# A change to a kernel

A Trainium2 kernel in raw Bass for eight cores. Each change is traced through the code before it is run; then its result is given, and at the end why.

## The inputs

From the reference program:

~~~python
kernel_name = 'mk_adj_preln_d2_adj_r2_20bb8a'
~~~

The reference program's inputs, by name, type and shape, before any split over the cores:

~~~text
x: float32 [8, 1024, 128]
adj: float32 [1024, 1024]
L0_gnn_Ws: float32 [3, 128, 128]
L0_gnn_bias: float32 [128]
L1_gnn_weight_1: float32 [128, 128, 7]
~~~

## The kernel

This version passes the check below. Parts that the changes do not touch are left out, as marked.

~~~python
from contextlib import ExitStack
import concourse.bass as bass
from concourse import mybir
F32 = mybir.dt.float32
F16 = mybir.dt.float16
BF16 = mybir.dt.bfloat16
I32 = mybir.dt.int32
ALU = mybir.AluOpType
ACT = mybir.ActivationFunctionType
AX = mybir.AxisListType
CORES = 8
P = 128
EXPONENT = 0x7F800000
ONE_ULP = 1 << 23
BIAS = 127
LEAST_DEGREE = 2.0 ** -45
PART_LOG = 14
PART = 2.0 ** PART_LOG
H_SCALE = 2.0 ** 11
ROW_ROOT = 32.5
EPS = 1e-5
SCALE_FIELD = 189
BATCHES = ((0, 1), (2,), (3,), (4,), (5,), (6,), (7,), (8,))
def build(nc, x, adj_t, w0, bias, w1, out):
    _, M, F = x.shape
    N = M * P
    HALF = N // 2
    Q = M // 2
    with ExitStack() as ctx:
        def sb(name, shape, dt=F32):
            return ctx.enter_context(nc.sbuf_tensor(name, shape, dt))
        def sem(name):
            return ctx.enter_context(nc.semaphore(name))
        A32 = sb("A32", [P, M, M, P])
        ATh = sb("ATh", [P, M, M, P], F16)
        ATl = sb("ATl", [P, M, M, P], F16)
        AZh = sb("AZh", [P, M, P], F16)
        AZl = sb("AZl", [P, M, P], F16)
        x_in = sb("x_in", [P, M, F])
        xb = sb("xb", [P, M, F])
        xn = sb("xn", [P, M, F])
        x2 = sb("x2", [P, M, F])
        R0 = sb("R0", [P, M, F])
        G = sb("G", [P, M, F])
        HW = sb("HW", [P, M, 2, F])
        HV = sb("HV", [P, M, 4, F])
        XV = sb("XV", [P, M, F])
        R = sb("R", [P, M, F])
# ... lines 49 to 54 left out
        wcat = [sb("w0_in", [P, 3, F]), sb("w1_in", [P, 7, F])]
        NB = [3, 4]
# ... lines 57 to 70 left out
        gmax = sb("gmax", [P, M + 1])
        gmax_bf = gmax[:, :].bitcast(BF16).rearrange("p (m h) -> p m h", h=2)
        gpow, scale, back = (sb(n, [P, M + 1]) for n in "gpow scale back".split())
        root_in, root, positive, rinv0, rinv, d0, d1, d2, dp, dinv, drho, dr2 = (
            sb(n, [P, M]) for n in "root_in root positive rinv0 rinv d0 d1 d2 dp dinv drho dr2".split())
        zw0, zrow1, alpha0, alpha1, ev2, ev3, ev4 = (
            sb(n, [P, M]) for n in "zw0 zrow1 alpha0 alpha1 ev2 ev3 ev4".split())
        squares = sb("squares", [P, 5])
# ... lines 79 to 82 left out
        wscale1, wback1, k0, c1k, dk = (
            sb(n, [P, 1]) for n in "wscale1 wback1 k0 c1k dk".split())
        c0, c0inv, c1, c1inv, c2, c2inv, c3, c3inv, c4, c4inv, grow, growp, growi, q2, q2p, q2i = (
            sb(n, [P, 1]) for n in
            "c0 c0inv c1 c1inv c2 c2inv c3 c3inv c4 c4inv grow growp growi q2 q2p q2i".split())
        def bank(name):
            return ctx.enter_context(nc.psum_tensor(name, [P, 512], F32))
        psY = [bank("psY0"), bank("psY1")]
        psT = [bank("psT0"), bank("psT1")]
        psW = [bank(f"psW{i}") for i in range(4)]
        Y_BANKS = (psY[0], psY[1], psW[0], psW[1], psW[2], psW[3], psT[0], psT[1])
        HW_BANKS = Y_BANKS[Q:]
        deg_ps = psY[0][:, 0:M]
        total_ps = psY[1][:, 0:M + 1]
        f_ps = psY[1][:, M + 1:M + 2]
        x_landed = [sem(f"x_landed{a}") for a in range(2)]
        adj_landed = [sem(f"adj_landed{k}") for k in range(M)]
        (w0_landed, w1_landed, bias_landed, out_landed, consts, ident_made, dve_step, w0_ready, w1_ready,
         gram, gram_max, total, scaled, at_hi, at_lo, at_lo_last, zd_hi, zd_lo,
         ln_var, ln_sd, ln_shift, xn_act, xn_pool, xn_dve, xT_done, hT_hi, hT_lo,
         w_hi, w_lo, w1_scaled, g_done, hw_done, hw_copied, g_copied, degrees, root_in_ready, root_ready, f_col, f_sum, z_scale,
         b_squares, b_roots, b_cols, b_row_ps, b_row, b_bc_ps, b_bound_read,
         z_hi, z_lo, y_done, r_made, r0_done, xb_done, x2_done, hv_ps, hv_copied, xv_made,
         result_made) = (sem(n) for n in """w0_landed w1_landed bias_landed out_landed consts ident_made dve_step w0_ready
         w1_ready gram gram_max total scaled at_hi at_lo at_lo_last zd_hi zd_lo
         ln_var ln_sd ln_shift xn_act xn_pool xn_dve xT_done hT_hi hT_lo
         w_hi w_lo w1_scaled g_done hw_done hw_copied g_copied degrees root_in_ready root_ready f_col f_sum z_scale
         b_squares b_roots b_cols b_row_ps b_row b_bc_ps b_bound_read
         z_hi z_lo y_done r_made r0_done xb_done x2_done hv_ps hv_copied xv_made result_made""".split())
        def half(a):
            return slice(a * HALF, (a + 1) * HALF)
        def node_tile(t):
            return slice(t * P, (t + 1) * P)
        def tiles(a):
            return range(a * Q, (a + 1) * Q)
        def in_bank(t):
            return slice((t % Q) * F, (t % Q + 1) * F)
        def g_tile(t):
            return psW[t // Q][:, in_bank(t)]
        def y_tile(p, t):
            if p == 2:
                return Y_BANKS[Q + t // 2][:, t % 2 * F:(t % 2 + 1) * F]
            return Y_BANKS[t][:, 0:F]
        def slot(r):
            return r + 1
        def batch_of(r):
            return [i for i, b in enumerate(BATCHES) if slot(r) in b][0]
        def y_count(p, t):
            return p * M + t + 1
        def z_ready(p, k):
            return p * M + k + 1
        def r_count(p, t):
            return {0: 0, 2: M, 3: 2 * M}[p] + t + 1
        def upper_half(ap):
            return ap.bitcast(BF16).rearrange("p (i h) -> p i h", h=2)[:, :, 1]
        block = ctx.enter_context(nc.Block())
        @block.sync
        def _(sp):
            def load_block(r):
                sp.dma_start(A32[:, r, :, :].rearrange("p k i -> p (k i)"), adj_t[r]).then_inc(adj_landed[r], 16)
            sp.dma_start(x_in[:, 0:Q, :], x[:, 0:Q, :]).then_inc(x_landed[0], 16)
            sp.dma_start(wcat[0][:, :, :], w0).then_inc(w0_landed, 16)
            sp.dma_start(x_in[:, Q:M, :], x[:, Q:M, :]).then_inc(x_landed[1], 16)
            for r in range(M):
                load_block(r)
            sp.dma_start(wcat[1][:, :, :], w1).then_inc(w1_landed, 16)
            sp.dma_start(bias_b[:, :], bias.partition_broadcast(P)).then_inc(bias_landed, 16)
            for t in range(M):
                sp.wait_ge(result_made, t + 1)
                sp.dma_start(out[t], result[:, t, :]).then_inc(out_landed, 16)
            sp.wait_ge(out_landed, 16 * M)
        @block.gpsimd
        def _(pool):
            nc.gpsimd.memset(ident[:, :], 0.0).then_inc(ident_made, 1)
            pool.wait_ge(ident_made, 1)
            nc.gpsimd.affine_select(out=ident[:, :], in_=ident[:, :], compare_op=ALU.not_equal, fill=1.0, base=0,
                                    pattern=[[-1, P]], channel_multiplier=1).then_inc(ident_made, 1)
            def zero_diagonal(out_ap, in_ap, done):
                nc.gpsimd.affine_select(out=out_ap, in_=in_ap, compare_op=ALU.not_equal, fill=0.0, base=0,
                                        pattern=[[-1, P]], channel_multiplier=1).then_inc(done, 1)
            def zero_hi(r):
                pool.wait_ge(at_hi, r + 1)
                zero_diagonal(AZh[:, r, :], ATh[:, r, r, :], zd_hi)
            def zero_lo(r):
                if r == M - 1:
                    pool.wait_ge(at_lo_last, 1)
                else:
                    pool.wait_ge(at_lo, r + 1)
                zero_diagonal(AZl[:, r, :], ATl[:, r, r, :], zd_lo)
            pool.wait_ge(w0_landed, 16)
            nc.gpsimd.tensor_tensor(wcat[0][:, 1, :], wcat[0][:, 1, :], wcat[0][:, 0, :], ALU.subtract).then_inc(w0_ready, 1)
            pool.wait_ge(w0_ready, 1)
            nc.gpsimd.tensor_scalar(wcat[0][:, 0, :], wcat[0][:, 0, :], 2.0, 1.0, ALU.mult, ALU.mult).then_inc(w0_ready, 1)
            pool.wait_ge(ln_shift, 1)
            for t in tiles(1):
                nc.gpsimd.tensor_scalar(xn[:, t, :], x_in[:, t, :], rstd[:, t:t + 1], shift[:, t:t + 1],
                                        ALU.mult, ALU.add).then_inc(xn_pool, 1)
            for r in range(M):
                zero_hi(r)
                zero_lo(r)
            pool.wait_ge(z_scale, 1)
            pool.wait_ge(w1_landed, 16)
            nc.gpsimd.tensor_tensor(wcat[1][:, 0:3, :], wcat[1][:, 0:3, :], wcat[1][:, 4:7, :], ALU.add).then_inc(w1_ready, 1)
            pool.wait_ge(bias_landed, 16)
            for a in range(2):
                pool.wait_ge(x_landed[a], 16)
                nc.gpsimd.tensor_tensor(xb[:, a * Q:(a + 1) * Q, :], x_in[:, a * Q:(a + 1) * Q, :],
                                        bias_b[:, :].unsqueeze(1).broadcast_to([P, Q, F]), ALU.add).then_inc(xb_done, 1)
            for a in range(2):
                pool.wait_ge(hw_copied, 2 * (a + 1))
# ... lines 193 to 195 left out
            for a in range(2):
                pool.wait_ge(ln_shift, 2 + a)
                t = tiles(a)[3]
                nc.gpsimd.tensor_scalar(xn[:, t, :], x2[:, t, :], rstd[:, t:t + 1], shift[:, t:t + 1],
                                        ALU.mult, ALU.add).then_inc(xn_pool, 1)
            for t in range(M):
                pool.wait_ge(x2_done, t + 1)
# ... lines 203 to 205 left out
        def _(act):
            def deviation(call, s):
                act.wait_ge(ln_var, call + 1)
                nc.scalar.activation(sd[:, s], var[:, s], ACT.Sqrt).then_inc(ln_sd, 1)
            def normalise(call, src, ts):
                act.wait_ge(ln_shift, call + 1)
                for t in ts:
                    nc.scalar.activation(xn[:, t, :], src[:, t, :], ACT.Identity, scale=rstd[:, t:t + 1],
                                         bias=shift[:, t:t + 1]).then_inc(xn_act, 1)
            def adjacency_hi(r):
                act.wait_ge(adj_landed[r], 16)
                act.wait_ge(scaled, batch_of(r) + 1)
                nc.scalar.activation(ATh[:, r, :, :], A32[:, r, :, :], ACT.Copy,
                                     scale=scale[:, slot(r):slot(r) + 1]).then_inc(at_hi, 1)
            def transposed(call, ps):
                act.wait_ge(xT_done, call + 1)
                nc.scalar.activation(hT[:, half(call)], ps[:, :], ACT.Relu, scale=1 / H_SCALE).then_inc(hT_hi, 1)
            def transposed_hi(call, ps):
                act.wait_ge(xT_done, call + 1)
                nc.scalar.activation(hTh[:, half(call % 2)], ps[:, :], ACT.Relu).then_inc(hT_hi, 1)
            def weights_hi():
                act.wait_ge(w1_scaled, 1)
                act.wait_ge(w1_ready, 1)
                nc.scalar.activation(Wh[:, :], wcat[1][:, 0:NB[1], :].rearrange("p k o -> p (k o)"), ACT.Copy,
                                     scale=wscale1[:, :]).then_inc(w_hi, 1)
            def split_hi(p, k, src, s):
                nc.scalar.activation(Zh[p % 2][:, k, :], src, ACT.Copy, scale=s).then_inc(z_hi, 1)
            def hw_to_sbuf(i):
                act.wait_ge(hw_done, i + 1)
                ps = HW_BANKS[i][:, :].rearrange("p (t w f) -> p t w f", t=2, w=2)
                nc.scalar.activation(HW[:, 2 * i:2 * i + 2, :, :], ps, ACT.Copy).then_inc(hw_copied, 1)
            def hv_to_sbuf(t):
                act.wait_ge(hv_ps, t + 1)
                nc.scalar.activation(HV[:, t, :, :].rearrange("p v f -> p (v f)"), psY[t % 2][:, :], ACT.Copy,
                                     scale=wback1[:, :]).then_inc(hv_copied, 1)
            act.wait_ge(consts, 5)
            nc.scalar.activation(first_root[:, :], seed[:, :], ACT.Sqrt)
            act.wait_ge(ident_made, 2)
            nc.scalar.activation(ident_bf[:, :], ident[:, :], ACT.Copy).then_inc(ident_made, 1)
            deviation(0, slice(0, M))
            normalise(0, x_in, tiles(0))
            adjacency_hi(0)
            transposed(0, psW[2])
            adjacency_hi(1)
            transposed(1, psW[3])
            for r in range(2, M):
                adjacency_hi(r)
            for a in range(2):
                act.wait_ge(g_done, (a + 1) * Q)
                nc.scalar.activation(G[:, a * Q:(a + 1) * Q, :].rearrange("p t f -> p (t f)"), psW[a][:, :],
                                     ACT.Copy).then_inc(g_copied, 1)
            act.wait_ge(root_in_ready, 1)
            nc.scalar.activation(root[:, :], root_in[:, :], ACT.Sqrt).then_inc(root_ready, 1)
            act.wait_ge(z_scale, 1)
            for k in range(M):
                act.wait_ge(g_copied, k // Q + 1)
                split_hi(0, k, G[:, k, :], zw0[:, k:k + 1])
            for i in range(Q):
                hw_to_sbuf(i)
            act.wait_ge(b_squares, 1)
            nc.scalar.activation(bcols[:, :], squares[:, :], ACT.Sqrt).then_inc(b_roots, 1)
            act.wait_ge(z_scale, 2)
            for t in range(M):
# ... lines 269 to 271 left out
            deviation(1, slice(0, Q))
            normalise(1, x2, tiles(0)[:1])
            transposed_hi(2, psW[0])
            act.wait_ge(z_scale, 3)
            hv_to_sbuf(0)
# ... lines 277 to 294 left out
        def _(pe):
            def norm_transposes(call, ps):
                for t in tiles(call % 2):
                    last = nc.tensor.transpose(ps[:, in_bank(t)], xn[:, t, :], ident[:, :])
                last.then_inc(xT_done, 1)
            def gram_of(blocks, ps):
                for i, b in enumerate(blocks):
                    last = nc.tensor.matmul(ps, upper_half(b), upper_half(b), start=(i == 0), stop=(i == len(blocks) - 1))
                return last
            def gram_bank(s):
                b = [i for i, batch in enumerate(BATCHES) if s in batch][0]
                i = BATCHES[b].index(s)
                return psT[b % 2][:, i * P:(i + 1) * P]
            def adjacency_gram(r):
                pe.wait_ge(adj_landed[r], 16)
                gram_of([A32[:, r, k, :] for k in range(M)], gram_bank(slot(r))).then_inc(gram, 1)
            def batch_total(b):
                pe.wait_ge(gram_max, b + 1)
                if b > 0:
                    pe.wait_ge(scaled, b)
                s = slice(BATCHES[b][0], BATCHES[b][-1] + 1)
                nc.tensor.matmul(total_ps[:, s], ones_bf[:, :], gmax_bf[:, s, 1], start=True, stop=True).then_inc(total, 1)
            def state_weights(out_ps, t, blocks):
                pe.wait_ge(hT_hi, t // Q + 1)
                return nc.tensor.matmul(out_ps, hT[:, node_tile(t)], wcat[0][:, blocks, :].rearrange("p k o -> p (k o)"),
                                        start=True, stop=True)
            def split_degrees(r):
                pe.wait_ge(at_hi, r + 1)
                pe.wait_ge(at_lo, r + 1)
                others = [k for k in range(M) if k != r]
                for part in (ATh, ATl):
                    for k in others:
                        nc.tensor.matmul(deg_ps[:, r:r + 1], part[:, r, k, :], ones_16[:, :],
                                         start=(part is ATh and k == others[0]), stop=False)
                pe.wait_ge(zd_hi, r + 1)
                nc.tensor.matmul(deg_ps[:, r:r + 1], AZh[:, r, :], ones_16[:, :], start=False, stop=False)
                pe.wait_ge(zd_lo, r + 1)
                nc.tensor.matmul(deg_ps[:, r:r + 1], AZl[:, r, :], ones_16[:, :], start=False, stop=True).then_inc(degrees, 1)
            def keep_clock_up(ps, n):
                for _ in range(n):
                    nc.tensor.matmul(ps[:, :], ident_bf[:, :], idle_src[:, :], start=True, stop=True)
            def first_products(t):
                state_weights(g_tile(t), t, slice(0, 1)).then_inc(g_done, 1)
            def second_products(i):
                for t in (2 * i, 2 * i + 1):
                    last = state_weights(HW_BANKS[i][:, t % 2 * 2 * F:(t % 2 + 1) * 2 * F], t, slice(1, 3))
                last.then_inc(hw_done, 1)
            def adjacency(p, t, k):
                if p < 2 and k == t:
                    return AZh[:, t, :], AZl[:, t, :]
                return ATh[:, t, k, :], ATl[:, t, k, :]
# ... lines 346 to 386 left out
            def hv_products(t):
                if t >= 2:
                    pe.wait_ge(hv_copied, t - 1)
                pe.wait_ge(w_lo, 1)
                pe.wait_ge(hT_lo, t // Q + 1)
                h, l, ps = hTh[:, node_tile(t)], hTl[:, node_tile(t)], psY[t % 2][:, :]
                nc.tensor.matmul(ps, h, Wh[:, :], start=True, stop=False)
                nc.tensor.matmul(ps, h, Wl[:, :], start=False, stop=False)
                nc.tensor.matmul(ps, l, Wh[:, :], start=False, stop=True).then_inc(hv_ps, 1)
            def column_of_product(k):
                for t in range(M):
                    product(2, t, [k])
            pe.wait_ge(ident_made, 3)
            pe.wait_ge(consts, 5)
            def gram_and_total(r, ps, fill):
                adjacency_gram(r)
                keep_clock_up(ps, fill)
                batch_total(r)
            keep_clock_up(psT[1], 2)
            pe.wait_ge(w0_ready, 2)
            gram_of([wcat[0][:, i, :] for i in range(NB[0])], gram_bank(0)).then_inc(gram, 1)
            keep_clock_up(psT[1], 2)
            gram_and_total(0, psT[1], 1)
            gram_and_total(1, psT[0], 1)
            pe.wait_ge(xn_act, Q)
            norm_transposes(0, psW[2])
            gram_and_total(2, psT[1], 1)
            pe.wait_ge(xn_pool, Q)
            norm_transposes(1, psW[3])
            adjacency_gram(3)
            split_degrees(0)
            batch_total(3)
            adjacency_gram(4)
            split_degrees(1)
            batch_total(4)
            adjacency_gram(5)
            keep_clock_up(psT[0], 1)
            split_degrees(2)
            batch_total(5)
            for t in tiles(0):
                first_products(t)
            adjacency_gram(6)
            split_degrees(3)
            batch_total(6)
            adjacency_gram(7)
            keep_clock_up(psT[0], 1)
            batch_total(7)
            split_degrees(4)
            for t in tiles(1):
                first_products(t)
            split_degrees(5)
            second_products(0)
            split_degrees(6)
            second_products(1)
            split_degrees(7)
            second_products(2)
            pe.wait_ge(f_col, 1)
            nc.tensor.matmul(f_ps, ones_bf[:, :], squares_bf[:, 1:2, 1], start=True, stop=True).then_inc(f_sum, 1)
            second_products(3)
            for k in range(M):
                for t in (0, 1):
# ... lines 448 to 452 left out
            pe.wait_ge(w1_ready, 1)
            gram_of([wcat[1][:, i, :] for i in range(NB[1])], psY[0][:, 0:P]).then_inc(gram, 1)
            product(0, 4, range(Q, M))
            product(0, 5, range(M))
# ... lines 457 to 470 left out
            product(1, M - 2, range(Q))
            pe.wait_ge(xn_act, Q + 1)
            pe.wait_ge(xn_dve, 1)
            pe.wait_ge(xn_pool, Q + 1)
            norm_transposes(2, psW[0])
            product(1, M - 2, range(Q, M))
# ... lines 477 to 481 left out
            hv_products(3)
            pe.wait_ge(xn_act, Q + 2)
            pe.wait_ge(xn_dve, 2)
            pe.wait_ge(xn_pool, Q + 2)
            norm_transposes(3, psW[1])
            column_of_product(1)
# ... lines 488 to 503 left out
        def _(dve):
            steps = [0]
            def step(instruction):
                instruction.then_inc(dve_step, 1)
                steps[0] += 1
                return steps[0]
            def tile_statistics(t, src, made=0):
                if made:
                    dve.wait_ge(x2_done, made)
                return step(nc.vector.bn_stats(bn6[:, t, :], src[:, t, :]))
            def norm_variance(ts, statistics):
                for t, n in zip(ts, statistics):
                    dve.wait_ge(dve_step, n)
                    last = nc.vector.bn_aggr(moments[:, t, :], bn6[:, t, :])
                dve.wait_ge(dve_step, step(last))
                s = slice(ts[0], ts[-1] + 1)
                nc.vector.tensor_scalar(var[:, s], moments[:, s, 1], EPS, None, ALU.add).then_inc(ln_var, 1)
            def norm_factors(call, s):
                dve.wait_ge(ln_sd, call + 1)
                n = step(nc.vector.reciprocal(r0[:, s], sd[:, s]))
                dve.wait_ge(dve_step, n)
                n = step(nc.vector.tensor_tensor(nt[:, s], r0[:, s], var[:, s], ALU.mult))
                dve.wait_ge(dve_step, n)
                n = step(nc.vector.scalar_tensor_tensor(nt2[:, s], nt[:, s], -0.5 * H_SCALE, r0[:, s], ALU.mult, ALU.mult))
                dve.wait_ge(dve_step, n)
                n = step(nc.vector.scalar_tensor_tensor(rstd[:, s], nt2[:, s], 1.5 * H_SCALE, r0[:, s], ALU.add, ALU.mult))
                dve.wait_ge(dve_step, n)
                nc.vector.scalar_tensor_tensor(shift[:, s], moments[:, s, 0], -1.0, rstd[:, s], ALU.mult,
                                               ALU.mult).then_inc(ln_shift, 1)
            def normalise(src, ts):
                for t in ts:
                    last = nc.vector.tensor_scalar(xn[:, t, :], src[:, t, :], moments[:, t, 0:1], rstd[:, t:t + 1],
                                                   ALU.subtract, ALU.mult)
                last.then_inc(xn_dve, 1)
            def transposed_lo(call, ps):
                h = half(call % 2)
                dve.wait_ge(hT_hi, call + 1)
                nc.vector.scalar_tensor_tensor(hTl[:, h], ps[:, :], 0.0, hTh[:, h], ALU.max, ALU.subtract).then_inc(hT_lo, 1)
            def power_of_two(out_ap, in_ap):
                return step(nc.vector.tensor_scalar(out_ap.bitcast(I32), in_ap.bitcast(I32), EXPONENT, None, ALU.bitwise_and))
            def half_exponent(out_ap, in_ap):
                return step(nc.vector.tensor_scalar(out_ap.bitcast(I32), in_ap.bitcast(I32), 1, EXPONENT,
                                                    ALU.logical_shift_right, ALU.bitwise_and))
            def inverse_power(out_ap, pow_ap, log):
                return nc.vector.tensor_scalar(out_ap.bitcast(I32), pow_ap.bitcast(I32), -1.0,
                                               float((2 * BIAS + log) * ONE_ULP), ALU.mult, ALU.add)
            def inverse_root(out_ap, half_ap, log):
                return nc.vector.tensor_scalar(out_ap.bitcast(I32), half_ap.bitcast(I32), -1.0,
                                               float((SCALE_FIELD + log) * ONE_ULP), ALU.mult, ALU.add)
            def batch_maximum(b):
                dve.wait_ge(gram, sum(len(batch) for batch in BATCHES[:b + 1]))
                n = len(BATCHES[b])
                s = slice(BATCHES[b][0], BATCHES[b][-1] + 1)
                nc.vector.tensor_reduce(gmax[:, s], psT[b % 2][:, 0:n * P].rearrange("p (m i) -> p m i", m=n), AX.X,
                                        ALU.max).then_inc(gram_max, 1)
            def batch_scale(b):
                dve.wait_ge(total, b + 1)
                s = slice(BATCHES[b][0], BATCHES[b][-1] + 1)
                n = half_exponent(gpow[:, s], total_ps[:, s])
                dve.wait_ge(dve_step, n)
                inverse_root(scale[:, s], gpow[:, s], PART_LOG).then_inc(scaled, 1)
                return n
            def adjacency_lo(r):
                dve.wait_ge(at_hi, r + 1)
                ks = slice(0, M)
                if r == M - 1:
                    nc.vector.scalar_tensor_tensor(ATl[:, r, r, :], A32[:, r, r, :], scale[:, slot(r):slot(r) + 1],
                                                   ATh[:, r, r, :], ALU.mult, ALU.subtract).then_inc(at_lo_last, 1)
                    ks = slice(0, M - 1)
                nc.vector.scalar_tensor_tensor(ATl[:, r, ks, :], A32[:, r, ks, :], scale[:, slot(r):slot(r) + 1],
                                               ATh[:, r, ks, :], ALU.mult, ALU.subtract).then_inc(at_lo, 1)
            def weights_lo():
                dve.wait_ge(w_hi, 1)
                nc.vector.scalar_tensor_tensor(Wl[:, :], wcat[1][:, 0:NB[1], :].rearrange("p k o -> p (k o)"), wscale1[:, :],
                                               Wh[:, :], ALU.mult, ALU.subtract).then_inc(w_lo, 1)
            def split_lo(p, k, src, s):
                nc.vector.scalar_tensor_tensor(Zl[p % 2][:, k, :], src, s, Zh[p % 2][:, k, :], ALU.mult,
                                               ALU.subtract).then_inc(z_lo, 1)
            nc.vector.memset(seed[:, :], 1.0).then_inc(consts, 1)
            nc.vector.memset(ones_bf[:, :], 1.0).then_inc(consts, 1)
            nc.vector.memset(ones_16[:, :], 1.0).then_inc(consts, 1)
            nc.vector.memset(ones_rows_bf[:, :], 1.0).then_inc(consts, 1)
            nc.vector.memset(idle_src[:, :], 0.0).then_inc(consts, 1)
            dve.wait_ge(x_landed[0], 16)
            statistics = [tile_statistics(t, x_in) for t in tiles(0)]
            dve.wait_ge(x_landed[1], 16)
            statistics += [tile_statistics(t, x_in) for t in tiles(1)]
            norm_variance(range(M), statistics)
            norm_factors(0, slice(0, M))
            batch_maximum(0)
            batch_scale(0)
            batch_maximum(1)
            batch_scale(1)
            adjacency_lo(0)
            batch_maximum(2)
            batch_scale(2)
            adjacency_lo(1)
            batch_maximum(3)
            batch_maximum(4)
            batch_scale(3)
            adjacency_lo(2)
            batch_scale(4)
            batch_maximum(5)
            adjacency_lo(3)
            batch_scale(5)
            batch_maximum(6)
            adjacency_lo(4)
            batch_scale(6)
            batch_maximum(7)
            adjacency_lo(5)
            dve.wait_ge(dve_step, batch_scale(7))
            n_back = step(nc.vector.tensor_scalar(back[:, :].bitcast(I32), gpow[:, :].bitcast(I32),
                                                  float((2 * BIAS - SCALE_FIELD - PART_LOG) * ONE_ULP), None, ALU.add))
            nc.vector.tensor_scalar(k0[:, :], scale[:, 0:1], 1 / 4, 2.0 ** 40, ALU.mult, ALU.min)
            adjacency_lo(6)
            adjacency_lo(7)
            dve.wait_ge(degrees, M)
            dve.wait_ge(dve_step, n_back)
            nc.vector.scalar_tensor_tensor(root_in[:, :], deg_ps, LEAST_DEGREE, back[:, 1:M + 1], ALU.max,
                                           ALU.mult).then_inc(root_in_ready, 1)
            n_pos = step(nc.vector.tensor_scalar(positive[:, :], deg_ps, 0.0, None, ALU.is_gt))
            dve.wait_ge(root_in_ready, 1)
            n = step(nc.vector.reciprocal(rinv0[:, :], root_in[:, :]))
            dve.wait_ge(dve_step, n)
            n_rinv = step(nc.vector.tensor_tensor(rinv[:, :], rinv0[:, :], positive[:, :], ALU.mult))
            dve.wait_ge(dve_step, n_rinv)
            nc.vector.tensor_reduce(squares[:, 1:2], rinv[:, :], AX.X, ALU.max).then_inc(f_col, 1)
            dve.wait_ge(root_ready, 1)
            n = step(nc.vector.reciprocal(d0[:, :], root[:, :]))
            dve.wait_ge(dve_step, n)
            n = step(nc.vector.tensor_tensor(d1[:, :], d0[:, :], root_in[:, :], ALU.mult))
            n_dp = step(nc.vector.tensor_tensor(dp[:, :], d0[:, :], positive[:, :], ALU.mult))
            dve.wait_ge(dve_step, n)
            n = step(nc.vector.scalar_tensor_tensor(d2[:, :], d1[:, :], -0.5, d0[:, :], ALU.mult, ALU.mult))
            dve.wait_ge(f_sum, 1)
            n_f = half_exponent(fpow[:, :], f_ps)
            dve.wait_ge(dve_step, n)
            n_d = step(nc.vector.scalar_tensor_tensor(dinv[:, :], d2[:, :], 1.5, dp[:, :], ALU.add, ALU.mult))
            dve.wait_ge(dve_step, n_f)
            n = step(inverse_root(frinv[:, :], fpow[:, :], 0))
            dve.wait_ge(dve_step, n)
            nc.vector.tensor_scalar(zw0[:, :], dinv[:, :], frinv[:, :], k0[:, :], ALU.mult, ALU.mult).then_inc(z_scale, 1)
            n_c0 = step(nc.vector.tensor_scalar(c0[:, :], frinv[:, :], k0[:, :], None, ALU.mult))
            n_2 = step(nc.vector.tensor_tensor(drho[:, :], rinv[:, :], gmax[:, 1:M + 1], ALU.mult))
            nc.vector.tensor_reduce(squares[:, 0:1], gmax[:, 1:M + 1], AX.X, ALU.max)
            nc.vector.tensor_scalar(squares[:, 4:5], gmax[:, 0:1], 1.0, None, ALU.mult)
            dve.wait_ge(dve_step, n_c0)
            n_c0 = step(inverse_power(c0inv[:, :], c0[:, :], 0))
            dve.wait_ge(dve_step, n_2)
            n_2 = step(nc.vector.tensor_tensor(dr2[:, :], drho[:, :], rinv[:, :], ALU.mult))
            dve.wait_ge(dve_step, n_2)
            n_sq = step(nc.vector.tensor_reduce(squares[:, 2:3], dr2[:, :], AX.X, ALU.max))
            dve.wait_ge(dve_step, n_c0)
            n_alpha = step(nc.vector.scalar_tensor_tensor(alpha0[:, :], dinv[:, :], c0inv[:, :], back[:, 1:M + 1],
                                                          ALU.mult, ALU.mult))
            for k in range(M):
                dve.wait_ge(z_hi, z_ready(0, k))
                split_lo(0, k, G[:, k, :], zw0[:, k:k + 1])
            dve.wait_ge(dve_step, n_alpha)
            def first_sum(t):
                dve.wait_ge(y_done, t + 1)
                dve.wait_ge(hw_copied, t // 2 + 1)
                nc.vector.scalar_tensor_tensor(R[:, t, :], y_tile(0, t), alpha0[:, t:t + 1], HW[:, t, 1, :],
                                               ALU.mult, ALU.subtract).then_inc(r_made, 1)
            def first_lo(t):
                dve.wait_ge(r_made, r_count(0, t))
                dve.wait_ge(z_hi, z_ready(1, t))
                split_lo(1, t, R[:, t, :], zrow1[:, t:t + 1])
            first_sum(0)
            first_sum(1)
            dve.wait_ge(gram, M + 2)
            dve.wait_ge(dve_step, n_sq)
            nc.vector.tensor_reduce(squares[:, 3:4], psY[0][:, 0:P], AX.X, ALU.max).then_inc(b_squares, 1)
            first_sum(2)
            dve.wait_ge(b_roots, 1)
            nc.vector.tensor_scalar(bcolp[:, :].bitcast(I32), bcols[:, :].bitcast(I32), EXPONENT, None,
                                    ALU.bitwise_and).then_inc(b_cols, 1)
            first_sum(3)
            dve.wait_ge(b_row_ps, 1)
            n = step(nc.vector.tensor_reduce(bmax[:, :], psY[0][0:5, 0:P], AX.X, ALU.max))
            dve.wait_ge(dve_step, n)
            nc.vector.tensor_scalar(bdiag[:, :], ident_bf[0:5, 0:5], bmax[:, :], None, ALU.mult).then_inc(b_row, 1)
            first_sum(4)
            dve.wait_ge(b_bc_ps, 1)
            nc.vector.tensor_scalar(bound[:, :], psY[0][:, 0:5], 2.0, 2.0 ** -50, ALU.mult, ALU.max).then_inc(b_bound_read, 1)
            dve.wait_ge(b_bound_read, 1)
            n = step(nc.vector.tensor_scalar(grow[:, :], bound[:, 2:3], ROW_ROOT, 1.0, ALU.mult, ALU.add))
# ... lines 691 to 697 left out
            n = step(inverse_power(growi[:, :], growp[:, :], -1))
            dve.wait_ge(dve_step, n_2)
            dve.wait_ge(dve_step, n)
            n = step(nc.vector.tensor_scalar(c1[:, :], c1k[:, :], growi[:, :], None, ALU.mult))
            dve.wait_ge(dve_step, n)
            nc.vector.tensor_scalar(zrow1[:, :], dinv[:, :], c1[:, :], None, ALU.mult).then_inc(z_scale, 1)
            n_c1 = step(inverse_power(c1inv[:, :], c1[:, :], 0))
            first_sum(5)
            for t in range(4):
                first_lo(t)
            first_sum(6)
            for t in range(4, 6):
                first_lo(t)
            first_sum(7)
            for t in range(6, M):
                first_lo(t)
            nc.vector.tensor_scalar(wback1[:, :], bound[:, 3:4], 0.5 / (PART * H_SCALE), None, ALU.mult)
            dve.wait_ge(dve_step, n_w)
            nc.vector.tensor_scalar(q2[:, :], bound[:, 0:1], ROW_ROOT, 1.0, ALU.mult, ALU.add).then_inc(w1_scaled, 1)
            n = step(nc.vector.tensor_scalar(c2inv[:, :], bound[:, 3:4], 4 / PART, None, ALU.mult))
            dve.wait_ge(w1_scaled, 1)
            n_q = power_of_two(q2p[:, :], q2[:, :])
            dve.wait_ge(dve_step, n_c1)
            n_alpha = step(nc.vector.scalar_tensor_tensor(alpha1[:, :], dinv[:, :], c1inv[:, :], back[:, 1:M + 1],
                                                          ALU.mult, ALU.mult))
            dve.wait_ge(dve_step, n)
            n = step(inverse_power(c2[:, :], c2inv[:, :], 0))
            nc.vector.tensor_scalar(ev2[:, :], back[:, 1:M + 1], c2inv[:, :], None, ALU.mult)
            dve.wait_ge(dve_step, n_q)
            n_q = step(inverse_power(q2i[:, :], q2p[:, :], -1))
            n_3 = step(nc.vector.tensor_scalar(c3inv[:, :], c2inv[:, :], q2p[:, :], 2.0, ALU.mult, ALU.mult))
            dve.wait_ge(dve_step, n)
            dve.wait_ge(dve_step, n_q)
            n = step(nc.vector.tensor_scalar(c3[:, :], c2[:, :], q2i[:, :], None, ALU.mult))
            dve.wait_ge(dve_step, n_3)
            n_4 = step(nc.vector.tensor_scalar(c4inv[:, :], c3inv[:, :], q2p[:, :], 2.0, ALU.mult, ALU.mult))
            nc.vector.tensor_scalar(ev3[:, :], back[:, 1:M + 1], c3inv[:, :], None, ALU.mult)
            dve.wait_ge(dve_step, n)
            nc.vector.tensor_scalar(c4[:, :], c3[:, :], q2i[:, :], None, ALU.mult).then_inc(z_scale, 1)
            dve.wait_ge(dve_step, n_4)
            n_ev = step(nc.vector.tensor_scalar(ev4[:, :], back[:, 1:M + 1], c4inv[:, :], None, ALU.mult))
            weights_lo()
            def second_state(t):
                dve.wait_ge(y_done, y_count(1, t))
                nc.vector.scalar_tensor_tensor(x2[:, t, :], y_tile(1, t), alpha1[:, t:t + 1], R0[:, t, :],
                                               ALU.mult, ALU.add).then_inc(x2_done, 1)
                return tile_statistics(t, x2, t + 1)
            def hv_lo(t):
                dve.wait_ge(hv_copied, t + 1)
                dve.wait_ge(z_hi, z_ready(2, t))
                split_lo(2, t, HV[:, t, 0, :], c2[:, :])
            dve.wait_ge(dve_step, n_alpha)
            dve.wait_ge(r0_done, 2)
            norm_variance(tiles(0), [second_state(t) for t in tiles(0)])
            norm_factors(1, slice(0, Q))
            normalise(x2, tiles(0)[1:3])
            statistics = [second_state(t) for t in tiles(1)[:2]]
            transposed_lo(2, psW[0])
            statistics += [second_state(t) for t in tiles(1)[2:]]
            norm_variance(tiles(1), statistics)
            norm_factors(2, slice(Q, M))
            normalise(x2, tiles(1)[1:3])
            dve.wait_ge(z_scale, 3)
            hv_lo(0)
            hv_lo(1)
            transposed_lo(3, psW[1])
            for t in range(2, M):
                hv_lo(t)
            dve.wait_ge(dve_step, n_ev)
            for p, v, ev, s in ((2, 1, ev2, c3), (3, 2, ev3, c4)):
                for t in range(M):
# ... lines 769 to 781 left out
_INS = ["x", "adj", "L0_gnn_Ws", "L0_gnn_bias", "L1_gnn_weight_1"]
def kernel(**inputs):
# ... lines 784 to 789 left out
    B, N, F = a["x"].shape
    M = N // P
# ... lines 792 to 797 left out
    for name in _INS:
        shape = a[name].shape[1:] if name == "x" else a[name].shape
        args.append(nc.dram_tensor(f"in_{name}_dram", shape, _mybir.dt.from_np(a[name].dtype), kind="ExternalInput").ap())
    args.append(nc.dram_tensor("out_0_dram", (M, P, F), _mybir.dt.float32, kind="ExternalOutput").ap())
# ... lines 802 to 806 left out
~~~

## The check

Each version is built for the chip and then run in the instruction-level simulator with its race detector on. The run must end, and the outputs must be finite and agree with the reference within bounds. A version can fail by a data race, a semaphore race, a deadlock, NaN or inf, wrong values, a read of memory that it has not written, or a refusal by the build. The simulator fills memory that was never written with NaN and refuses most reads of bytes that still belong to an earlier tile.

## Change 1, to the kernel above

~~~diff
--- before.py
+++ after.py
@@ -20,7 +20,7 @@
 ROW_ROOT = 32.5
 EPS = 1e-5
 SCALE_FIELD = 189
-BATCHES = ((0, 1), (2,), (3,), (4,), (5,), (6,), (7,), (8,))
+BATCHES = ((0,), (1,), (2, 3), (4, 5), (6, 7, 8))
 def build(nc, x, adj_t, w0, bias, w1, out):
     _, M, F = x.shape
     N = M * P
@@ -124,7 +124,7 @@
                 return Y_BANKS[Q + t // 2][:, t % 2 * F:(t % 2 + 1) * F]
             return Y_BANKS[t][:, 0:F]
         def slot(r):
-            return r + 1
+            return r
         def batch_of(r):
             return [i for i, b in enumerate(BATCHES) if slot(r) in b][0]
         def y_count(p, t):
@@ -141,9 +141,11 @@
             def load_block(r):
                 sp.dma_start(A32[:, r, :, :].rearrange("p k i -> p (k i)"), adj_t[r]).then_inc(adj_landed[r], 16)
             sp.dma_start(x_in[:, 0:Q, :], x[:, 0:Q, :]).then_inc(x_landed[0], 16)
+            load_block(0)
+            sp.dma_start(x_in[:, Q:M, :], x[:, Q:M, :]).then_inc(x_landed[1], 16)
+            load_block(1)
             sp.dma_start(wcat[0][:, :, :], w0).then_inc(w0_landed, 16)
-            sp.dma_start(x_in[:, Q:M, :], x[:, Q:M, :]).then_inc(x_landed[1], 16)
-            for r in range(M):
+            for r in range(2, M):
                 load_block(r)
             sp.dma_start(wcat[1][:, :, :], w1).then_inc(w1_landed, 16)
             sp.dma_start(bias_b[:, :], bias.partition_broadcast(P)).then_inc(bias_landed, 16)
@@ -169,15 +171,17 @@
                 else:
                     pool.wait_ge(at_lo, r + 1)
                 zero_diagonal(AZl[:, r, :], ATl[:, r, r, :], zd_lo)
+            zero_hi(0)
+            zero_lo(0)
             pool.wait_ge(w0_landed, 16)
             nc.gpsimd.tensor_tensor(wcat[0][:, 1, :], wcat[0][:, 1, :], wcat[0][:, 0, :], ALU.subtract).then_inc(w0_ready, 1)
             pool.wait_ge(w0_ready, 1)
             nc.gpsimd.tensor_scalar(wcat[0][:, 0, :], wcat[0][:, 0, :], 2.0, 1.0, ALU.mult, ALU.mult).then_inc(w0_ready, 1)
             pool.wait_ge(ln_shift, 1)
-            for t in tiles(1):
+            for t in tiles(0):
                 nc.gpsimd.tensor_scalar(xn[:, t, :], x_in[:, t, :], rstd[:, t:t + 1], shift[:, t:t + 1],
                                         ALU.mult, ALU.add).then_inc(xn_pool, 1)
-            for r in range(M):
+            for r in range(1, M):
                 zero_hi(r)
                 zero_lo(r)
             pool.wait_ge(z_scale, 1)
@@ -242,14 +246,19 @@
             nc.scalar.activation(first_root[:, :], seed[:, :], ACT.Sqrt)
             act.wait_ge(ident_made, 2)
             nc.scalar.activation(ident_bf[:, :], ident[:, :], ACT.Copy).then_inc(ident_made, 1)
+            adjacency_hi(0)
             deviation(0, slice(0, M))
-            normalise(0, x_in, tiles(0))
-            adjacency_hi(0)
+            adjacency_hi(1)
+            normalise(0, x_in, tiles(1)[:2])
+            adjacency_hi(2)
+            adjacency_hi(3)
+            normalise(0, x_in, tiles(1)[2:])
+            adjacency_hi(4)
+            adjacency_hi(5)
             transposed(0, psW[2])
-            adjacency_hi(1)
             transposed(1, psW[3])
-            for r in range(2, M):
-                adjacency_hi(r)
+            adjacency_hi(6)
+            adjacency_hi(7)
             for a in range(2):
                 act.wait_ge(g_done, (a + 1) * Q)
                 nc.scalar.activation(G[:, a * Q:(a + 1) * Q, :].rearrange("p t f -> p (t f)"), psW[a][:, :],
@@ -402,37 +411,31 @@
                 adjacency_gram(r)
                 keep_clock_up(ps, fill)
                 batch_total(r)
-            keep_clock_up(psT[1], 2)
+            keep_clock_up(psW[0], 4)
+            gram_and_total(0, psW[0], 1)
+            keep_clock_up(psW[0], 2)
+            gram_and_total(1, psW[0], 1)
+            adjacency_gram(2)
+            split_degrees(0)
+            adjacency_gram(3)
+            batch_total(2)
+            adjacency_gram(4)
+            adjacency_gram(5)
+            split_degrees(1)
+            batch_total(3)
+            pe.wait_ge(xn_pool, Q)
+            norm_transposes(0, psW[2])
+            adjacency_gram(6)
+            split_degrees(2)
+            pe.wait_ge(xn_act, Q)
+            norm_transposes(1, psW[3])
+            split_degrees(3)
             pe.wait_ge(w0_ready, 2)
-            gram_of([wcat[0][:, i, :] for i in range(NB[0])], gram_bank(0)).then_inc(gram, 1)
-            keep_clock_up(psT[1], 2)
-            gram_and_total(0, psT[1], 1)
-            gram_and_total(1, psT[0], 1)
-            pe.wait_ge(xn_act, Q)
-            norm_transposes(0, psW[2])
-            gram_and_total(2, psT[1], 1)
-            pe.wait_ge(xn_pool, Q)
-            norm_transposes(1, psW[3])
-            adjacency_gram(3)
-            split_degrees(0)
-            batch_total(3)
-            adjacency_gram(4)
-            split_degrees(1)
+            adjacency_gram(7)
+            gram_of([wcat[0][:, i, :] for i in range(NB[0])], gram_bank(M)).then_inc(gram, 1)
             batch_total(4)
-            adjacency_gram(5)
-            keep_clock_up(psT[0], 1)
-            split_degrees(2)
-            batch_total(5)
-            for t in tiles(0):
-                first_products(t)
-            adjacency_gram(6)
-            split_degrees(3)
-            batch_total(6)
-            adjacency_gram(7)
-            keep_clock_up(psT[0], 1)
-            batch_total(7)
             split_degrees(4)
-            for t in tiles(1):
+            for t in range(M):
                 first_products(t)
             split_degrees(5)
             second_products(0)
@@ -586,40 +589,35 @@
             nc.vector.memset(idle_src[:, :], 0.0).then_inc(consts, 1)
             dve.wait_ge(x_landed[0], 16)
             statistics = [tile_statistics(t, x_in) for t in tiles(0)]
+            batch_maximum(0)
             dve.wait_ge(x_landed[1], 16)
-            statistics += [tile_statistics(t, x_in) for t in tiles(1)]
+            statistics += [tile_statistics(t, x_in) for t in tiles(1)[:1]]
+            batch_scale(0)
+            statistics += [tile_statistics(t, x_in) for t in tiles(1)[1:]]
             norm_variance(range(M), statistics)
+            batch_maximum(1)
+            adjacency_lo(0)
+            batch_scale(1)
             norm_factors(0, slice(0, M))
-            batch_maximum(0)
-            batch_scale(0)
-            batch_maximum(1)
-            batch_scale(1)
-            adjacency_lo(0)
             batch_maximum(2)
             batch_scale(2)
             adjacency_lo(1)
+            adjacency_lo(2)
             batch_maximum(3)
+            batch_scale(3)
+            adjacency_lo(3)
+            adjacency_lo(4)
             batch_maximum(4)
-            batch_scale(3)
-            adjacency_lo(2)
-            batch_scale(4)
-            batch_maximum(5)
-            adjacency_lo(3)
-            batch_scale(5)
-            batch_maximum(6)
-            adjacency_lo(4)
-            batch_scale(6)
-            batch_maximum(7)
+            dve.wait_ge(dve_step, batch_scale(4))
             adjacency_lo(5)
-            dve.wait_ge(dve_step, batch_scale(7))
             n_back = step(nc.vector.tensor_scalar(back[:, :].bitcast(I32), gpow[:, :].bitcast(I32),
                                                   float((2 * BIAS - SCALE_FIELD - PART_LOG) * ONE_ULP), None, ALU.add))
-            nc.vector.tensor_scalar(k0[:, :], scale[:, 0:1], 1 / 4, 2.0 ** 40, ALU.mult, ALU.min)
+            nc.vector.tensor_scalar(k0[:, :], scale[:, M:M + 1], 1 / 4, 2.0 ** 40, ALU.mult, ALU.min)
             adjacency_lo(6)
             adjacency_lo(7)
             dve.wait_ge(degrees, M)
             dve.wait_ge(dve_step, n_back)
-            nc.vector.scalar_tensor_tensor(root_in[:, :], deg_ps, LEAST_DEGREE, back[:, 1:M + 1], ALU.max,
+            nc.vector.scalar_tensor_tensor(root_in[:, :], deg_ps, LEAST_DEGREE, back[:, 0:M], ALU.max,
                                            ALU.mult).then_inc(root_in_ready, 1)
             n_pos = step(nc.vector.tensor_scalar(positive[:, :], deg_ps, 0.0, None, ALU.is_gt))
             dve.wait_ge(root_in_ready, 1)
@@ -644,9 +642,9 @@
             dve.wait_ge(dve_step, n)
             nc.vector.tensor_scalar(zw0[:, :], dinv[:, :], frinv[:, :], k0[:, :], ALU.mult, ALU.mult).then_inc(z_scale, 1)
             n_c0 = step(nc.vector.tensor_scalar(c0[:, :], frinv[:, :], k0[:, :], None, ALU.mult))
-            n_2 = step(nc.vector.tensor_tensor(drho[:, :], rinv[:, :], gmax[:, 1:M + 1], ALU.mult))
-            nc.vector.tensor_reduce(squares[:, 0:1], gmax[:, 1:M + 1], AX.X, ALU.max)
-            nc.vector.tensor_scalar(squares[:, 4:5], gmax[:, 0:1], 1.0, None, ALU.mult)
+            n_2 = step(nc.vector.tensor_tensor(drho[:, :], rinv[:, :], gmax[:, 0:M], ALU.mult))
+            nc.vector.tensor_reduce(squares[:, 0:1], gmax[:, 0:M], AX.X, ALU.max)
+            nc.vector.tensor_scalar(squares[:, 4:5], gmax[:, M:M + 1], 1.0, None, ALU.mult)
             dve.wait_ge(dve_step, n_c0)
             n_c0 = step(inverse_power(c0inv[:, :], c0[:, :], 0))
             dve.wait_ge(dve_step, n_2)
@@ -654,7 +652,7 @@
             dve.wait_ge(dve_step, n_2)
             n_sq = step(nc.vector.tensor_reduce(squares[:, 2:3], dr2[:, :], AX.X, ALU.max))
             dve.wait_ge(dve_step, n_c0)
-            n_alpha = step(nc.vector.scalar_tensor_tensor(alpha0[:, :], dinv[:, :], c0inv[:, :], back[:, 1:M + 1],
+            n_alpha = step(nc.vector.scalar_tensor_tensor(alpha0[:, :], dinv[:, :], c0inv[:, :], back[:, 0:M],
                                                           ALU.mult, ALU.mult))
             for k in range(M):
                 dve.wait_ge(z_hi, z_ready(0, k))
@@ -718,11 +716,11 @@
             dve.wait_ge(w1_scaled, 1)
             n_q = power_of_two(q2p[:, :], q2[:, :])
             dve.wait_ge(dve_step, n_c1)
-            n_alpha = step(nc.vector.scalar_tensor_tensor(alpha1[:, :], dinv[:, :], c1inv[:, :], back[:, 1:M + 1],
+            n_alpha = step(nc.vector.scalar_tensor_tensor(alpha1[:, :], dinv[:, :], c1inv[:, :], back[:, 0:M],
                                                           ALU.mult, ALU.mult))
             dve.wait_ge(dve_step, n)
             n = step(inverse_power(c2[:, :], c2inv[:, :], 0))
-            nc.vector.tensor_scalar(ev2[:, :], back[:, 1:M + 1], c2inv[:, :], None, ALU.mult)
+            nc.vector.tensor_scalar(ev2[:, :], back[:, 0:M], c2inv[:, :], None, ALU.mult)
             dve.wait_ge(dve_step, n_q)
             n_q = step(inverse_power(q2i[:, :], q2p[:, :], -1))
             n_3 = step(nc.vector.tensor_scalar(c3inv[:, :], c2inv[:, :], q2p[:, :], 2.0, ALU.mult, ALU.mult))
@@ -731,11 +729,11 @@
             n = step(nc.vector.tensor_scalar(c3[:, :], c2[:, :], q2i[:, :], None, ALU.mult))
             dve.wait_ge(dve_step, n_3)
             n_4 = step(nc.vector.tensor_scalar(c4inv[:, :], c3inv[:, :], q2p[:, :], 2.0, ALU.mult, ALU.mult))
-            nc.vector.tensor_scalar(ev3[:, :], back[:, 1:M + 1], c3inv[:, :], None, ALU.mult)
+            nc.vector.tensor_scalar(ev3[:, :], back[:, 0:M], c3inv[:, :], None, ALU.mult)
             dve.wait_ge(dve_step, n)
             nc.vector.tensor_scalar(c4[:, :], c3[:, :], q2i[:, :], None, ALU.mult).then_inc(z_scale, 1)
             dve.wait_ge(dve_step, n_4)
-            n_ev = step(nc.vector.tensor_scalar(ev4[:, :], back[:, 1:M + 1], c4inv[:, :], None, ALU.mult))
+            n_ev = step(nc.vector.tensor_scalar(ev4[:, :], back[:, 0:M], c4inv[:, :], None, ALU.mult))
             weights_lo()
             def second_state(t):
                 dve.wait_ge(y_done, y_count(1, t))
~~~

### Trace

1. The diff, hunk by hunk.
 - `BATCHES` becomes five batches, with the weight slot last (8).
 - `slot(r)` becomes `r`, so columns of `scale`, `gmax`, `gpow`, `back` shift.
 - SP load order: blocks 0 and 1 move between the x halves and w0.
 - Pool: `zero_hi(0)`/`zero_lo(0)` come first, and layer norm takes `tiles(0)`.
 - ACT: `adjacency_hi` calls interleave with `deviation(0)`, `normalise` on `tiles(1)`, and `transposed`.
 - PE: new gram, total, degree and transpose order; the idle matmuls go to `psW[0]`; the weight gram goes to `gram_bank(M)`.
 - DVE: new order of `batch_maximum`, `batch_scale`, `adjacency_lo`; `k0` reads `scale[:, M:M + 1]`.
 - Remaining hunks: `back[:, 0:M]`, `gmax[:, 0:M]`, `gmax[:, M:M + 1]` replace the shifted columns.

2. Gram counts. PE increments `gram` in slot order 0 to 8. DVE waits for the summed batch lengths: 1, 2, 4, 6, 9. The later `dve.wait_ge(gram, M + 2)` is 10, met by the w1 gram as the tenth increment. Counts agree.

3. Do the gram banks clash? `in_bank` places Q tiles of F in a bank, and the transposes fit F = P = 128, with M = 8 and Q = 4.
 - Slot 0 is `psT[0][:, 0:128]`; slot 1 is `psT[1][:, 0:128]`.
 - Slots 2 and 3 are `psT[0]` columns 0 to 255, written after `batch_total(0)` waited `gram_max` 1.
 - Slots 4 and 5 are in `psT[1]`, after `gram_max` 2.
 - Slots 6, 7, 8 are in `psT[0]`, ending at column 384, after `batch_total(3)` waited `gram_max` 4.
 A `start=True` in slot 3 clears only written-bits; slot 2's finished data stay, as the Trainium skill's PSUM page states. DVE reads each batch only after its last gram, while PE works in another bank. This closes.

4. Totals. `batch_total(b)` waits `scaled >= b`, and `batch_scale` posts `scaled` after waiting for its `total_ps` read, so PE never writes `psY[1]` during a DVE read. Columns are 0, 1, 2:4, 4:6, 6:9, inside M + 1 = 9. `f_ps` is column 9. Closes.

5. `psW[0]` as idle target: it next receives `first_products(0..3)`, also from PE with `start=True`. No other engine reads it before `g_done`. `psW[2]` and `psW[3]` are rewritten by `second_products`; all eight `first_products` come first, and t = 4 waits `hT_hi` 2, after ACT read both transposes. `psT[0]` is reused by `second_products(2)` after `gram_max` 5. Closes.

6. Can the new order deadlock?
 - PE gram 0, DVE maximum 0, PE total 0, DVE scale 0, ACT `adjacency_hi(0)`.
 - DVE `norm_variance` gives `ln_var` 1, ACT does `deviation(0)`, and `adjacency_lo(0)` needs only `at_hi` 1.
 - Total 2 needs `gram_max` 2 and `scaled` 1. `scaled` 2 releases `adjacency_hi(1)`; `norm_factors` needs `ln_sd` 1, issued already.
 - `split_degrees(0)` needs `at_lo` 1 and `zd_hi`/`zd_lo` 1, which Pool now makes first. Gram 4 then releases maximum 2, and `scaled` 3 releases `adjacency_hi(2)` and `(3)`.
 - `split_degrees(1)` needs Pool's `zero_lo(1)`, after w0 and `ln_shift` 1; both arrive without it. Total 4 then gives `scaled` 4, releasing `adjacency_hi(4)`, `(5)`.
 - `norm_transposes(0)` needs `xn_pool` 4, now from `tiles(0)`, the right half; `norm_transposes(1)` needs `xn_act` 4 from `tiles(1)`, two plus two.
 - `split_degrees(3)` needs `at_lo` 4. DVE has `adjacency_lo(3)`, `(4)` before maximum 4. Gram 9 and total 5 give `scaled` 5, and then `adjacency_hi(6)`, `(7)`.
 No cycle appears.

7. Column shift. `adjacency_lo(r)` and `adjacency_hi(r)` use `slot(r)` = r. `back[:, 0:M]` pairs with adjacency; `gmax[:, M:M + 1]` and `scale[:, M:M + 1]` with the weights. Values are consistent.

8. Same-engine reads on DVE. The Trainium skill's VectorE page says the pipeline flush does not make a same-engine read-after-write safe; it names a semaphore as a remedy, and says one intervening DVE op also removed the stale read in its measurements. In the printed code the dependent pairs on this queue carry a wait: `gpow` through `dve.wait_ge(dve_step, n)`, `x2` through `x2_done`, `R` through `r_made`.
 `back` reads `gpow[:, :]`, whose columns 6:9 are the last written: `half_exponent` is the step that `batch_scale(4)` returns and waits on. Closed.

9. Who orders `k0`? It reads `scale[:, M:M + 1]`, column 8. The writer is the last instruction of `batch_scale(4)`: `inverse_root(scale[:, s], gpow[:, s], PART_LOG).then_inc(scaled, 1)` with s = 6:9, taking `scaled` to 5. It does not increment `dve_step`.
 The waits between it and `k0`:
 - `dve.wait_ge(dve_step, batch_scale(4))`: the returned `n` is that of `half_exponent`, before `inverse_root`, so it says nothing of the scale write.
 - `adjacency_lo(5)`: `dve.wait_ge(at_hi, 6)`. The sixth `at_hi` comes from `adjacency_hi(5)`, which waits `scaled` at `batch_of(5) + 1` = 4. That covers batch 3, not batch 4.
 - `n_back` posts a step that nobody waits on before `k0`.
 No wait therefore covers the fifth `scaled`. The first one is in `adjacency_lo(6)`, through `at_hi` 7 and `scaled` 5, and it stands after `k0`.

10. Did the old code have this gap? There `k0` read `scale[:, 0:1]`, written in batch 0, and `adjacency_lo(0)` waited `at_hi` 1, itself behind `scaled` 1. The old read was ordered by a chain through ACT. The move of the weight slot into the last batch removes that chain.
 Could the two intervening DVE instructions serve? The skill reports them as enough for the measured stale reads, but they are no semaphore ordering, and a detector that goes by ordering sees an unordered write and read of column 8.

11. Remaining places. `drho` and `squares[:, 4:5]` read `gmax` long after `total` 5, which depends on `gram_max` 5. `alpha0`, `ev2` to `ev4` follow the wait on `n_back`. `rstd`/`shift` for Pool and ACT follow `ln_shift` 1. Some PE and ACT lines are left out, `product` in part; the changed lines before them do not depend on them.

12. Weighing. Banks, counts, values and progress all hold. The one fault is `k0` reading `scale[:, 8:9]` with no wait on its producer on the same engine, on every schedule. The forecast is a data race report in SBUF on `scale`; the residual chance of passing lies in the detector accepting the intervening instructions.

Verdict before the run: it fails with a data race (chance of passing: 10 in 100).

### Result

The version failed with a data race.

~~~text
RaceCondition: Single-core race (core 0)
READ(scale) without proper synchronization with prior op WRITE(scale) which is DVE instruction #47, but this READ is only synchronized with DVE instructions through #46.
Prior Instruction I-2475 : DVE TensorScalarPtr wait:S[dve_step]>=18 out=[dt.int32@scale_set+6:[[9, 128], [1, 3]]] in=[dt.int32@gpow_set+6:[[9, 128], [1, 3]], -1, 1702887424] op0=AluOpType.mult reverse0=False op1=AluOpType.add reverse1=False apply_transpose=False is_tensor_scalar_addr=False is_scalar_tensor_tensor=False is_tensor_tensor_scan=False negate_second_output=False  update:S[scaled]++1
Current Instruction I-2480 : DVE TensorScalarPtr out=[dt.float32@k0_set:[[1, 128], [1, 1]]] in=[dt.float32@scale_set+8:[[9, 128], [1, 1]], 0.25, 1099511627776] op0=AluOpType.mult reverse0=False op1=AluOpType.min reverse1=False apply_transpose=False is_tensor_scalar_addr=False is_scalar_tensor_tensor=False is_tensor_tensor_scan=False negate_second_output=False 
~~~

## Trying a fix

Step 9 found this. DVE instruction #47 (I-2475) is `batch_scale(4)`'s write of `scale` at +6, three columns, posting `scaled`; the `k0` read (I-2480) takes +8, synchronized only through #46. The repair must make DVE wait for the fifth `scaled` before `k0`.

~~~diff
--- before.py
+++ after.py
@@ -613,4 +613,5 @@
             n_back = step(nc.vector.tensor_scalar(back[:, :].bitcast(I32), gpow[:, :].bitcast(I32),
                                                   float((2 * BIAS - SCALE_FIELD - PART_LOG) * ONE_ULP), None, ALU.add))
+            dve.wait_ge(scaled, len(BATCHES))
             nc.vector.tensor_scalar(k0[:, :], scale[:, M:M + 1], 1 / 4, 2.0 ** 40, ALU.mult, ALU.min)
             adjacency_lo(6)
~~~

Five `batch_scale` calls each add one to `scaled`, so the wait for 5 covers the write of column 8. All five producers precede it on the DVE queue, so it cannot deadlock, and it changes no count. `gpow`, `gmax` and `back` reads already have covering waits, and the bank reuse holds. The remaining risk is a second fault hidden by this one, perhaps touching left-out lines or numeric bounds. Chance of passing: 90 in 100.

The patched version passed the check.

The run confirms that the fifth `scaled` orders the `k0` read and that no second fault was hidden behind it. The patch cures the fault and keeps all of change 1. The wait adds no dependence that the next DVE instruction lacks: `adjacency_lo(6)` already depends on that count through ACT. By the printed code, moving the `k0` line below `adjacency_lo(6)` would order the read as well, through `at_hi` 7 and `scaled` 5; that version was not run. The patched version was not run on a chip.

## Why change 1 failed

The rule comes from the message: with no drain between the two, the detector wants a wait that covers the producer, directly or through a chain of waits, even when reader and writer are both on DVE.

In the original kernel `scale[:, 0:1]` was written in batch 0, and `adjacency_lo(0)` covered it through `at_hi` 1 and `scaled` 1. Change 1 moves the weight slot to batch 4, whose `scale` write no wait covers before `adjacency_lo(6)`, and `k0` reads it before that.

On a chip likely only the checker objects: the VectorE page says the drain does not protect such a read, but in its measurements one intervening DVE op removed the staleness, and two stand here.

The trace in hindsight. Step 9 decided it: `half_exponent` "says nothing of the scale write", and `at_hi` 6 reaches only `scaled` 4.

Step 8 is false where it says "the dependent pairs on this queue carry a wait": the pair from `inverse_root` to `k0` carries none, as step 9 then shows.

The result settles step 10's doubt: two intervening DVE instructions do not satisfy the detector. The patched version, which adds only the wait, bears out the simulator side of steps 2 to 7. Step 11 set aside left-out PE and ACT lines without resting the finding on them.

To carry over. When a change moves a write later or a read earlier, check for every reader, those on the writer's own engine included, that some wait, chain of waits or explicit drain covers the instruction writing the value, not merely an earlier step whose number a helper returns.
